# A change to a kernel

A Trainium2 kernel in raw Bass. Each change is traced through the code before it is run; then its result is given, and at the end why.

## The inputs

From the reference program:

~~~python
kernel_name = 'mk_gnn_ffn_d4_gnn_r32_c1dbd3'
~~~

The reference program's inputs, by name, type and shape:

~~~text
x: float32 [3125, 256]
src: int32 [50000]
dst: int32 [50000]
edge_type_6: int32 [50000]
edge_type_64: int32 [50000]
L0_gnn_query_emb: float32 [256]
L0_gnn_Wq: float32 [256, 256]
L0_gnn_bq: float32 [256]
L0_gnn_Wk: float32 [256, 256]
L0_gnn_bk: float32 [256]
L0_gnn_Wv: float32 [256, 256]
L0_gnn_bv: float32 [256]
L0_gnn_rel_w: float32 [64, 64]
L0_gnn_Wo: float32 [256, 256]
L0_gnn_bo: float32 [256]
L0_gnn_gamma: float32 [256]
L0_gnn_beta: float32 [256]
L0_ffn_router_w: float32 [8, 256]
L0_ffn_w1: float32 [8, 256, 256]
L0_ffn_b1: float32 [8, 256]
L0_ffn_w2: float32 [8, 256, 256]
L0_ffn_b2: float32 [8, 256]
L1_gnn_W: float32 [6, 256, 256]
L1_gnn_b: float32 [6, 256]
L1_gnn_in_proj_w: float32 [768, 256]
L1_gnn_in_proj_b: float32 [768]
L1_gnn_attn_out_w: float32 [256, 256]
L1_gnn_attn_out_b: float32 [256]
L1_gnn_proj_w: float32 [256, 256]
L1_gnn_proj_b: float32 [256]
L1_ffn_Wr: float32 [256, 8]
L1_ffn_br: float32 [8]
L1_ffn_ln_g: float32 [8, 256]
L1_ffn_ln_b: float32 [8, 256]
L1_ffn_W1: float32 [8, 256, 1024]
L1_ffn_b1: float32 [8, 1024]
L1_ffn_W2: float32 [8, 1024, 256]
L1_ffn_b2: float32 [8, 256]
L2_gnn_W: float32 [256, 256]
L2_gnn_b: float32 [256]
L2_ffn_Wr: float32 [256, 8]
L2_ffn_br: float32 [8]
L2_ffn_W1: float32 [8, 256, 256]
L2_ffn_b1: float32 [8, 256]
L2_ffn_g1: float32 [8, 256]
L2_ffn_be1: float32 [8, 256]
L2_ffn_m1: float32 [8, 256]
L2_ffn_v1: float32 [8, 256]
L2_ffn_W2: float32 [8, 256, 256]
L2_ffn_b2: float32 [8, 256]
L2_ffn_g2: float32 [8, 256]
L2_ffn_be2: float32 [8, 256]
L2_ffn_m2: float32 [8, 256]
L2_ffn_v2: float32 [8, 256]
L2_ffn_Wo: float32 [8, 256, 256]
L2_ffn_bo: float32 [8, 256]
L3_gnn_W: float32 [256, 256]
L3_gnn_b: float32 [256]
L3_ffn_sW1: float32 [256, 256]
L3_ffn_sb1: float32 [256]
L3_ffn_sW2: float32 [256, 128]
L3_ffn_sb2: float32 [128]
L3_ffn_sW3: float32 [128, 256]
L3_ffn_sb3: float32 [256]
L3_ffn_eW1: float32 [4, 256, 128]
L3_ffn_eb1: float32 [4, 128]
L3_ffn_eW2: float32 [4, 128, 64]
L3_ffn_eb2: float32 [4, 64]
L3_ffn_eW3: float32 [4, 64, 256]
L3_ffn_eb3: float32 [4, 256]
L3_ffn_gW: float32 [256, 4]
L3_ffn_gb: float32 [4]
~~~

## The kernel

This version passes the check below. Parts that the changes do not touch are left out, as marked.

~~~python
from contextlib import ExitStack
import numpy as np
import concourse.bass as bass
from concourse import mybir
F32 = mybir.dt.float32
I32 = mybir.dt.int32
U32 = mybir.dt.uint32
ALU = mybir.AluOpType
ACT = mybir.ActivationFunctionType
AX = mybir.AxisListType
ds = bass.ds
N = 3125
D = 256
K2 = D // 128
P = 125
T = N // P
# ... lines 17 to 20 left out
CH = 128
NQ = 4
CQ = 98
C = NQ * CQ
REAL = -(-E // CH)
HEADS = 4
HD = D // HEADS
R6 = 6
R64 = 64
WN = 20
NW = -(-N // WN)
WR = R6 * WN
VB = 4
# ... lines 34 to 42 left out
        self.multiplied = ph.sem()
        self.finished = ph.sem()
        self.mixed = ph.sem()
        self.hold = ph.sem()
def round_up(a, b):
    return -(-a // b) * b
VT = round_up(REAL + T - 1, VB)
VW = round_up(REAL + NW - 1, VB)
AHEAD = 3
VT_PAD = round_up(VT + AHEAD * VB, 2)
VW_PAD = round_up(VW + AHEAD * VB, 2)
SLOTS = 4
# ... lines 55 to 63 left out
def tiles_of_batch(engine, tile_of_visit, k, tiles):
    return [engine.value_load(tile_of_visit[0:1, ds(k * VB + i, 1)], min_val=0, max_val=tiles - 1) for i in range(VB)]
class Gather:
    def __init__(self, env, st, ph, table, index_of_visit, batches):
        self.env, self.table, self.index_of_visit, self.batches = env, table, index_of_visit, batches
        self.index = sb(env, st, "index", [128, SLOTS, VB], I32)
        self.rows = sb(env, st, "gathered_rows", [128, SLOTS, VB, D])
        self.indexed = ph.sem()
        self.freed = ph.sem()
        self.hold = ph.sem()
# ... lines 74 to 77 left out
    def scalar(self, act, k, slot):
        act.wait_ge(self.freed, k + 1)
        act.sem_inc(self.hold, 1)
        act.activation(self.index[:, slot, :], self.index_of_visit[:, ds(k * VB, VB)], ACT.Copy).then_inc(self.indexed, 1)
# ... lines 82 to 94 left out
        self.env = env
# ... lines 96 to 98 left out
        self.first = env.phase == 0
        self.used = 0
        env.phase += 1
    def sem(self):
        s = self.set[self.used]
        self.used += 1
        return s
# ... lines 106 to 110 left out
def sb(env, stack, name, shape, dt=F32):
    return stack.enter_context(env.nc.sbuf_tensor(f"{name}_{env.phase}", shape, dt))
def ps(env, stack, name, shape, dt=F32):
    return stack.enter_context(env.nc.psum_tensor(f"{name}_{env.phase}", shape, dt))
def setup_phase(env, a):
    nc = env.nc
    ph = Phase(env)
# ... lines 118 to 122 left out
        before = sb(env, st, "before", [CQ, NQ, 256])
        key = sb(env, st, "key", [128, 2])
# ... lines 125 to 140 left out
        made, step, on_pe, loaded = ph.sem(), ph.sem(), ph.sem(), ph.sem()
# ... lines 142 to 172 left out
                def done(ins):
                    n[0] += 1
                    ins.then_inc(step, 1)
                    v.wait_ge(step, n[0])
# ... lines 177 to 274 left out
def stats_phase(env, x, mean=None, rstd=None):
    nc = env.nc
    mean, rstd = mean or env.mean, rstd or env.rstd
    ph = Phase(env)
# ... lines 279 to 283 left out
        summed, whole, rooted, step = ph.sem(), ph.sem(), ph.sem(), ph.sem()
        with nc.Block() as block:
            @block.sync
            def _(sp):
                ph.clear_other()
            @block.gpsimd
            def _(pool):
                pool.memset(eps[:], 1e-5).then_inc(whole, 1)
# ... lines 292 to 303 left out
            def _(act):
                act.wait_ge(whole, 2)
                act.activation(std[:], mv[:, :, 1:2].rearrange("p t o -> p (t o)"), ACT.Sqrt,
                               bias=eps[:]).then_inc(rooted, 1)
def norm_phase(env):
    ph = Phase(env)
    step = ph.sem()
    with env.nc.Block() as block:
        @block.sync
        def _(sp):
            ph.clear_other()
        @block.vector
        def _(v):
            v.tensor_tensor(env.normed[:], env.x[:], env.mean[:].unsqueeze(2).to_broadcast([P, T, D]),
                            ALU.subtract).then_inc(step, 1)
            v.wait_ge(step, 1)
            v.tensor_tensor(env.normed[:], env.normed[:], env.rstd[:].unsqueeze(2).to_broadcast([P, T, D]),
                            ALU.mult).then_inc(step, 1)
def project_phase(env, w, bias, cols, kind, out_table=None):
    nc = env.nc
    ph = Phase(env)
    banks = -(-cols // 512)
    with ExitStack() as st:
# ... lines 327 to 330 left out
        rows = sb(env, st, "rows", [P, GT, cols])
        query = sb(env, st, "query", [128, K2])
        query_s = sb(env, st, "query_s", [128, K2])
        turned = ps(env, st, "turned", [128, 2, K2 * 256])
        prod = ps(env, st, "prod", [128, 2, banks, 512])
        w_landed, query_scaled = ph.sem(), ph.sem()
        normed_ready, transposed, x_t_ready, multiplied = ph.sem(), ph.sem(), ph.sem(), ph.sem()
# ... lines 338 to 340 left out
        with nc.Block() as block:
# ... lines 342 to 361 left out
            def _(v):
# ... lines 363 to 366 left out
                with v.Fori(0, G) as g:
# ... lines 368 to 374 left out
                    for i in range(GT):
                        t = g * GT + i
                        v.wait_ge(multiplied, t + 1 + GT)
                        for b in range(banks):
                            s = slice(b * 512, min(cols, b * 512 + 512))
                            here = prod[0:P, i % 2, b, 0:s.stop - s.start]
                            if bias is None:
                                ins = v.tensor_copy(rows[:, i, s], here)
                            else:
                                ins = v.tensor_tensor(rows[:, i, s], here, bias_bc[:, s], ALU.add)
# ... lines 385 to 419 left out
            def _(act):
# ... lines 421 to 423 left out
                with act.Fori(0, G) as g:
                    for i in range(GT):
# ... lines 426 to 428 left out
                        if kind == "qkv":
                            for k in range(K2):
                                ins = act.activation(x_t[:, i, k, :], turned[:, i % 2, k * P:(k + 1) * P],
                                                     ACT.Identity, bias=query_s[:, k:k + 1])
                            ins.then_inc(x_t_ready, 1)
                        else:
                            act.activation(x_t[:, i].rearrange("p k n -> p (k n)"), turned[:, i % 2, 0:K2 * P],
                                           ACT.Copy).then_inc(x_t_ready, 1)
def make_hits(v, env, out, key_of_edge, width, k):
    return v.tensor_tensor(out, env.iota[:, 0:width].unsqueeze(1).to_broadcast([128, VB, width]),
                           key_of_edge[:, ds(k * VB, VB)].unsqueeze(2).to_broadcast([128, VB, width]), ALU.is_equal)
def score_phase(env):
    nc = env.nc
    ph = Phase(env)
    batches = VT // VB
    with ExitStack() as st:
        rel_raw = sb(env, st, "rel_raw", [R64, HD])
        rel_w = sb(env, st, "rel_w", [R64, HD])
        gather = Gather(env, st, ph, env.k_table, env.src_of_visit, batches)
        hit = sb(env, st, "hit", [128, SLOTS, VB, 128])
        hit_type = sb(env, st, "hit_type", [128, SLOTS, VB, R64])
        hit_t = sb(env, st, "hit_t", [128, SLOTS, VB * 128])
# ... lines 451 to 453 left out
        ps_hit = ps(env, st, "ps_hit", [128, VB * 128])
# ... lines 455 to 458 left out
        hits_made, turned, turned_copied, multiplied, q_copied, summed, scored = [ph.sem() for _ in range(7)]
        with nc.Block() as block:
            @block.sync
            def _(sp):
                ph.clear_other()
                sp.dma_start(rel_raw[:], env.a["L0_gnn_rel_w"]).then_inc(rel_landed, 16)
            @block.gpsimd
            def _(pool):
                gather.gpsimd(pool)
            @block.vector
            def _(v):
                v.wait_ge(rel_landed, 16)
                v.tensor_scalar(rel_w[:], rel_raw[:], 0.2, None, ALU.mult).then_inc(rel_scaled, 1)
                v.sem_inc(gather.freed, SLOTS)
                v.sem_inc(scored, 2)
                v.memset(env.scores[:, VT:VT_PAD, :], 0.0)
                def hits(k, slot):
                    make_hits(v, env, hit[:, slot], env.rel_dst, 128, k)
                    make_hits(v, env, hit_type[:, slot], env.type64, R64, k).then_inc(hits_made, 1)
                hits(0, 0)
                hits(1, 1)
                def one_batch(k, slot, lap):
                    v.wait_ge(turned, k + 1)
                    hits(k + 2, (slot + 2) % SLOTS)
                    gather.wait(v, slot, lap)
                    v.wait_ge(multiplied, k + 1)
                    k_rows = gather.rows[:, slot].rearrange("p v (h d) -> p v h d", h=HEADS)
                    rel = ps_rel[:, slot % 2, 0:VB * HD].rearrange("p (v d) -> p v d", v=VB)
                    v.tensor_tensor(terms[:].rearrange("p v (h d) -> p v h d", h=HEADS), k_rows,
                                    rel.unsqueeze(2).to_broadcast([128, VB, HEADS, HD]), ALU.add).then_inc(gather.freed, 1)
                    v.wait_ge(gather.freed, k + (1 + SLOTS))
                    v.wait_ge(q_copied, k + (1 + SLOTS))
                    v.tensor_tensor(terms[:], terms[:], q_rows[:, slot], ALU.mult).then_inc(summed, 1)
                    v.wait_ge(summed, k + 1)
                    v.tensor_reduce(env.scores[:, ds(k * VB, VB), :], terms[:].rearrange("p v (h d) -> p v h d", h=HEADS),
                                    AX.X, ALU.add).then_inc(scored, 1)
# ... lines 495 to 497 left out
            def _(pe):
                pe.wait_ge(rel_scaled, 1)
                def turn(k, slot):
                    pe.wait_ge(hits_made, k + 1)
                    pe.wait_ge(turned_copied, k + 1)
                    for i in range(VB):
                        pe.transpose(ps_hit[:, i * 128:(i + 1) * 128], hit[:, slot, i, :], env.ident[:])
                        mm = pe.transpose(ps_type[0:R64, i * 128:(i + 1) * 128], hit_type[:, slot, i, :], env.ident[:])
                    mm.then_inc(turned, 1)
                turn(0, 0)
                def one_batch(k, slot, lap):
                    turn(k + 1, (slot + 1) % SLOTS)
                    pe.wait_ge(turned_copied, k + 1 + 1)
                    pe.wait_ge(q_copied, k + (1 + SLOTS - 2))
                    pe.wait_ge(scored, k + 1)
                    for i in range(VB):
                        tile = pe.value_load(env.tile_of_visit[0:1, ds(k * VB + i, 1)], min_val=0, max_val=T - 1)
                        pe.matmul(ps_q[:, slot % 2, i, :], hit_t[0:P, slot, i * 128:(i + 1) * 128],
                                  env.q[:, ds(tile, 1), :].rearrange("p o d -> p (o d)"), start=True, stop=True)
                        mm = pe.matmul(ps_rel[:, slot % 2, i * HD:(i + 1) * HD], type_t[:, slot, i * 128:(i + 1) * 128],
                                       rel_w[:], start=True, stop=True)
                    mm.then_inc(multiplied, 1)
                batch_loop(pe, batches, 0, one_batch)
            @block.scalar
            def _(act):
                act.sem_inc(turned_copied, 1)
                act.sem_inc(q_copied, SLOTS)
                def copy(k, slot):
                    if not isinstance(k, int) or k >= SLOTS:
                        act.wait_ge(multiplied, k - (SLOTS - 1))
                    act.wait_ge(turned, k + 1)
                    act.activation(hit_t[:, slot], ps_hit[:], ACT.Copy)
                    act.activation(type_t[:, slot], ps_type[0:R64, :], ACT.Copy).then_inc(turned_copied, 1)
                for k in range(2):
                    gather.scalar(act, k, k)
                copy(0, 0)
                def one_batch(k, slot, lap):
                    gather.scalar(act, k + 2, (slot + 2) % SLOTS)
                    copy(k + 1, (slot + 1) % SLOTS)
                    act.wait_ge(multiplied, k + 1)
                    if not isinstance(k, int) or k >= SLOTS:
# ... lines 539 to 624 stand in the diff
    ph = Phase(env)
    batches = VT // VB
# ... lines 627 to 739 stand in the diff
    with ExitStack() as st:
        w_sb = sb(env, st, "w_sb", [128, K2, D])
        bias_bc = sb(env, st, "bias_bc", [P, D])
        rden = sb(env, st, "rden", [P, T, HEADS])
        alone = sb(env, st, "alone", [P, T])
        degree = sb(env, st, "degree", [P, 2, T])
        root = sb(env, st, "root", [P, 2, T])
        v_own = sb(env, st, "v_own", [P, T, D])
        msg = sb(env, st, "msg", [P, GT, D])
        msg_t = sb(env, st, "msg_t", [128, GT, K2 * P])
        turned_ps = ps(env, st, "turned_ps", [128, 2, 512])
        prod = ps(env, st, "prod", [128, 2, 512])
        w_landed, step, rooted, scaled, msg_ready = [ph.sem() for _ in range(5)]
        transposed, copied, multiplied, added, own = [ph.sem() for _ in range(5)]
        with nc.Block() as block:
            @block.sync
            def _(sp):
                ph.clear_other()
                sp.dma_start(w_sb[:], env.a["L0_gnn_Wo"].rearrange("(k p) n -> p k n", p=128)).then_inc(w_landed, 16)
                sp.dma_start(bias_bc[:], env.row("L0_gnn_bo").to_broadcast([P, D])).then_inc(w_landed, 16)
                sp.dma_start(v_own[:], env.v_table.rearrange("(t p) d -> p t d", p=P)).then_inc(w_landed, 16)
            @block.vector
            def _(v):
                deg = env.sums[:, :, D + HEADS:D + HEADS + 1].rearrange("p t o -> p (t o)")
                v.tensor_scalar(rden[:], env.sums[:, :, D:D + HEADS], 1e-30, None, ALU.max).then_inc(step, 1)
# ... lines 765 to 775 left out
                with v.Fori(0, G) as g:
# ... lines 777 to 787 left out
                    for i in range(GT):
                        t = g * GT + i
                        here = env.sums[:, ds(t, 1), 0:D].rearrange("p o d -> p (o d)")
# ... lines 791 to 797 left out
                        v.wait_ge(multiplied, t + 1 + GT)
                        v.tensor_tensor(here, prod[0:P, i % 2, 0:D], own_t, ALU.add).then_inc(added, 1)
            @block.tensor
            def _(pe):
                pe.sem_inc(transposed, GT)
                pe.sem_inc(multiplied, GT)
                pe.wait_ge(w_landed, 48)
                with pe.Fori(0, G) as g:
# ... lines 806 to 813 left out
                    for i in range(GT):
# ... lines 815 to 820 left out
                        mm.then_inc(multiplied, 1)
            @block.scalar
            def _(act):
# ... lines 824 to 826 left out
                with act.Fori(0, G) as g:
                    for i in range(GT):
                        t = g * GT + i
                        act.wait_ge(multiplied, t + 1)
                        act.wait_ge(transposed, t + 1 + GT)
                        act.activation(msg_t[:, i, :], turned_ps[:, i % 2, 0:K2 * P], ACT.Copy).then_inc(copied, 1)
def affine_phase(env):
    nc = env.nc
    ph = Phase(env)
# ... lines 836 to 838 left out
        landed, step = ph.sem(), ph.sem()
        with nc.Block() as block:
            @block.sync
            def _(sp):
                ph.clear_other()
                sp.dma_start(gamma[:], env.row("L0_gnn_gamma").to_broadcast([P, D])).then_inc(landed, 16)
                sp.dma_start(beta[:], env.row("L0_gnn_beta").to_broadcast([P, D])).then_inc(landed, 16)
# ... lines 846 to 864 left out
    ph = Phase(env)
# ... lines 866 to 868 left out
        def _(sp):
            ph.clear_other()
            sp.dma_start(env.out.rearrange("(t p) d -> p t d", p=P), env.x[:]).then_inc(stored, 16)
            sp.wait_ge(stored, 16)
def router_phase(env, kind):
    nc = env.nc
    ph = Phase(env)
# ... lines 876 to 882 left out
    with ExitStack() as st:
# ... lines 884 to 906 left out
        landed, normed_ready, transposed, copied, kept, multiplied, added, own_added = [ph.sem() for _ in range(8)]
        step, exped, gated, gate_ready, gate_turned, gate_copied, biased, bias_added, hold = [ph.sem() for _ in range(9)]
        zeroed, zeros_stored = ph.sem(), ph.sem()
        loads = 2 + (b is not None) + (shared_bias is not None)
        with nc.Block() as block:
# ... lines 912 to 927 left out
            def _(pool):
                if kind == "L0":
                    pool.memset(zeros[:], 0.0).then_inc(zeroed, 1)
            @block.vector
            def _(v):
                v.wait_ge(landed, 16 * loads)
                v.sem_inc(added, 2)
                with v.Fori(0, G) as g:
# ... lines 936 to 953 left out
                    for i in range(GT):
                        t = g * GT + i
                        v.wait_ge(multiplied, t + 1 + GT)
                        here = logits[:, ds(t, 1), :].rearrange("p o e -> p (o e)")
# ... lines 958 to 962 left out
                def done(ins):
                    n[0] += 1
                    ins.then_inc(step, 1)
                    v.wait_ge(step, n[0])
# ... lines 967 to 1084 left out
UNIT = 256
UT = UNIT // 128
# ... lines 1087 to 1091 left out
        self.env, self.count_ps, ne = env, count_ps, 8
# ... lines 1093 to 1101 left out
        self.end = [sb(env, st, f"end{j}", [P, ne]) for j in range(2)]
        self.slot = sb(env, st, "slot", [P, 2, T])
# ... lines 1104 to 1107 left out
        env, cols = self.env, T * self.ne
# ... lines 1109 to 1114 left out
        env, ne = self.env, self.ne
# ... lines 1116 to 1126 left out
        now, step = 0, 1
# ... lines 1128 to 1132 left out
        upto = self.sum[now]
# ... lines 1134 to 1139 left out
        at, step = 0, 1
# ... lines 1141 to 1145 left out
        end = self.end[at]
# ... lines 1147 to 1156 left out
        for c, one in enumerate((one_a, one_b)):
# ... lines 1158 to 1162 left out
    ph = Phase(env)
# ... lines 1164 to 1172 left out
        rows = sb(env, st, "rows", [128, n_slots, UT, D])
# ... lines 1174 to 1182 left out
        turned, x_ready, multiplied, activated, finished, copied, used = [ph.sem() for _ in range(7)]
# ... lines 1184 to 1237 left out
                def turn(j, s, lap):
                    pe.wait_ge(landed[s], lap * (16 * loads) + 16 * loads)
                    for c in range(UT):
                        for k in range(K2):
                            mm = pe.transpose(turn_ps[:, k * UNIT + c * 128:k * UNIT + (c + 1) * 128],
                                              rows[:, s, c, k * 128:(k + 1) * 128], env.ident[:])
                    mm.then_inc(turned, 1)
# ... lines 1245 to 1313 left out
        self.env, self.layers, self.w_last, self.k_last, self.ring, self.s = env, layers, w_last, k_last, ring, s
        self.pieces = hidden_pieces(layers)
    def tensor(self, pe, x_cols, first, tiles, hidden_ps, out_ps, offset=0):
        s, j, before = self.s, 0, 0
# ... lines 1318 to 1334 left out
        last = self.layers[-1]
# ... lines 1336 to 1348 left out
    def scalar(self, act, column, first, hidden_ps, offset=0):
# ... lines 1350 to 1369 left out
    ph = Phase(env)
# ... lines 1371 to 1447 left out
                def done(ins):
                    n[0] += 1
                    ins.then_inc(folded, 1)
                    v.wait_ge(folded, n[0])
# ... lines 1452 to 1457 left out
                    done(v.tensor_tensor(shift, shift, raw["be" + j][:], ALU.add))
# ... lines 1459 to 1467 left out
    ph = Phase(env)
    batches = visits // VB
    with ExitStack() as st:
        gather = Gather(env, st, ph, table, index_of_visit, batches)
        hit = sb(env, st, "hit", [128, SLOTS, VB, rows])
        sum_ps = ps(env, st, "sum_ps", [128, SLOTS, VB, D])
        cleared, hits_made, summed = [ph.sem() for _ in range(3)]
        with nc.Block() as block:
            @block.sync
            def _(sp):
                ph.clear_other()
            @block.gpsimd
            def _(pool):
                pool.memset(sums[:], 0.0).then_inc(cleared, 1)
                gather.gpsimd(pool)
            @block.scalar
            def _(act):
                batch_loop(act, batches, 0, lambda k, slot, lap: gather.scalar(act, k, slot))
# ... lines 1486 to 1491 left out
                def one_batch(k, slot, lap):
                    make_hits(v, env, hit[:, (slot + 2) % SLOTS], key_of_edge, rows, k + 2).then_inc(hits_made, 1)
                    v.wait_ge(gather.freed, k + (1 + SLOTS))
                    for i in range(VB):
                        tile = v.value_load(tile_of_visit[0:1, ds(k * VB + i, 1)], min_val=0, max_val=tiles - 1)
                        v.wait_ge(summed, k * VB + (i + SLOTS * VB))
                        here = sums[:, ds(tile, 1), :].rearrange("p o c -> p (o c)")
                        v.tensor_tensor(here, here, sum_ps[0:rows, slot, i, :], ALU.add).then_inc(summed, 1)
# ... lines 1500 to 1503 left out
                def one_batch(k, slot, lap):
                    pe.wait_ge(hits_made, k + 1)
                    pe.wait_ge(summed, k * VB + VB)
                    gather.wait(pe, slot, lap)
                    for i in range(VB):
                        mm = pe.matmul(sum_ps[0:rows, slot, i, :], hit[:, slot, i, 0:rows], gather.rows[:, slot, i, :],
                                       start=True, stop=True)
                    mm.then_inc(gather.freed, 1)
                batch_loop(pe, batches, 0, one_batch)
def move_phase(env, to_dram):
    ph = Phase(env)
# ... lines 1515 to 1517 left out
        def _(sp):
            ph.clear_other()
            rows = env.x_table.rearrange("(t p) d -> p t d", p=P)
            if to_dram:
                sp.dma_start(rows, env.x[:]).then_inc(moved, 16)
            else:
                sp.dma_start(env.x[:], rows).then_inc(moved, 16)
            sp.wait_ge(moved, 16)
WB = 2
NWP = round_up(NW, 2 * WB)
def relation_attention_phase(env):
    nc = env.nc
    ph = Phase(env)
    a = env.a
    M = WB * WR
    batches = NWP // WB
# ... lines 1534 to 1543 left out
        score = sb(env, st, "score", [WR, 2, WB * HEADS, WR])
# ... lines 1545 to 1547 left out
        weight = sb(env, st, "weight", [WR, WB * HEADS * WN])
# ... lines 1549 to 1552 left out
        score_ps = ps(env, st, "score_ps", [128, WB, 512])
        weight_ps = ps(env, st, "weight_ps", [128, 512])
        o_ps = ps(env, st, "o_ps", [128, 512])
        landed, taken, turned, turned_copied, projected, qk_out, v_out = [ph.sem() for _ in range(7)]
        scored, masked, topped, lowered, exped, summed, inverted, chosen = [ph.sem() for _ in range(8)]
        weighed, weights_out, attended, o_out, stored, hold = [ph.sem() for _ in range(6)]
# ... lines 1559 to 1591 left out
                def turn(k):
                    pe.wait_ge(taken, k + 1)
                    pe.wait_ge(turned_copied, k + 1)
                    for c in range(K2):
                        for j in range(WB):
                            mm = pe.transpose(turn_ps[:, (c * WB + j) * WR:(c * WB + j + 1) * WR],
                                              s_rows[:, j, c * 128:(c + 1) * 128], env.ident[0:WR, 0:WR])
                    mm.then_inc(turned, 1)
# ... lines 1600 to 1736 left out
def relation_output_phase(env):
    nc = env.nc
    ph = Phase(env)
    a = env.a
    with ExitStack() as st:
# ... lines 1742 to 1752 left out
        w_landed, turned, turned_copied, mixed, h_out, projected, added, biased, normed_made = [ph.sem() for _ in range(9)]
        o_landed = [ph.sem() for _ in range(GT)]
        with nc.Block() as block:
# ... lines 1756 to 1824 left out
            def _(act):
# ... lines 1826 to 1828 left out
                with act.Fori(0, G) as g:
# ... lines 1830 to 1834 left out
                    for i in range(GT):
# ... lines 1836 to 1838 left out
                        for m in range(K2):
                            ins = act.activation(h_t[:, i, m * P:(m + 1) * P], h_ps[:, i % 2, m * P:(m + 1) * P],
                                                 ACT.Identity, bias=out_b[:, m:m + 1])
                        ins.then_inc(h_out, 1)
def spread_phase(env, kind):
    nc = env.nc
    ph = Phase(env)
    with ExitStack() as st:
        own = sb(env, st, "own", [P, T, D]) if kind == "L3" else None
        bias_bc = sb(env, st, "bias_bc", [P, D])
        landed, step = ph.sem(), ph.sem()
        with nc.Block() as block:
            @block.sync
            def _(sp):
                ph.clear_other()
                if kind == "L3":
                    sp.dma_start(own[:], env.k_table.rearrange("(t p) d -> p t d", p=P)).then_inc(landed, 16)
                    sp.dma_start(bias_bc[:], env.row("L3_gnn_b").to_broadcast([P, D])).then_inc(landed, 16)
            @block.vector
            def _(v):
                n = [0]
                def done(ins):
                    n[0] += 1
                    ins.then_inc(step, 1)
                    v.wait_ge(step, n[0])
                y, x = env.node_sums[:], env.x[:]
                scale = (env.norm2 if kind == "L2" else env.norm3)[:].unsqueeze(2).to_broadcast([P, T, D])
# ... lines 1866 to 1875 left out
    ph = Phase(env)
# ... lines 1877 to 1889 left out
        for which, e, d1, d2 in sizes:
# ... lines 1891 to 1907 left out
            def _(sp):
                ph.clear_other()
                for tile, src in loads:
                    sp.dma_start(tile[:], src).then_inc(landed, 16)
            @block.tensor
            def _(pe):
                pe.wait_ge(landed, 16 * len(loads))
                with pe.Fori(0, G) as g:
                    for n, x in enumerate(experts):
                        x.tensor(pe, lambda k, lo, size: env.x_t[:, k, ds(g * GN + lo, size)], g * total + firsts[n],
                                 g * (5 * GT) + n * GT, hidden_ps, out_ps, firsts[n])
            @block.scalar
            def _(act):
                act.wait_ge(landed, 16 * len(loads))
                act.sem_inc(sems.activated, ring)
                with act.Fori(0, G) as g:
                    for n, x in enumerate(experts):
                        x.scalar(act, g, g * total + firsts[n], hidden_ps, firsts[n])
            @block.vector
            def _(v):
                v.sem_inc(sems.mixed, 5)
                with v.Fori(0, G) as g:
                    for n, x in enumerate(experts):
                        x.vector(v, lambda t: env.ones[0:P, 0:1] if n == 0 else
                                 env.gates[:, ds(t, 1), n - 1:n].rearrange("p o e -> p (o e)"),
                                 g * (5 * GT) + n * GT, g, out_ps)
def routing_buffers(env, st):
    env.gates = sb(env, st, "gates", [P, T, 8])
    env.rows = sb(env, st, "rows_all", [P, T, D])
    env.gate_of_choice = sb(env, st, "gate_of_choice", [P, 2, T])
    env.slots = sb(env, st, "slots", [P, 2, T], I32)
    env.expert_of_unit = sb(env, st, "expert_of_unit", [1, UNITS], I32)
def build(nc, a, out, stop=99):
    env = Env(nc, a, out)
    with ExitStack() as st:
        env.sem_sets = [[st.enter_context(nc.semaphore(f"set{s}_{i}")) for i in range(24)] for s in range(2)]
        env.gathered = [st.enter_context(nc.semaphore(f"gathered_{s}")) for s in range(SLOTS)]
        env.gathered_base = [0] * SLOTS
        env.scattered = st.enter_context(nc.semaphore("scattered"))
        env.scatter_base = 0
        env.mean = sb(env, st, "mean", [P, T])
        env.rstd = sb(env, st, "rstd", [P, T])
        env.mean2 = sb(env, st, "mean2", [P, T])
        env.rstd2 = sb(env, st, "rstd2", [P, T])
        env.norm2 = sb(env, st, "norm2", [P, T])
        env.norm3 = sb(env, st, "norm3", [P, T])
        env.ident = sb(env, st, "ident", [128, 128])
        env.ones = sb(env, st, "ones", [128, 128])
        env.iota = sb(env, st, "iota", [128, VW_PAD])
        env.part = sb(env, st, "part", [128, 1])
        env.tile_of_visit = sb(env, st, "tile_of_visit", [1, VT_PAD], I32)
        env.window_of_visit = sb(env, st, "window_of_visit", [1, VW_PAD], I32)
        env.src_of_visit = sb(env, st, "src_of_visit", [128, VT_PAD], I32)
        env.message_of_visit = sb(env, st, "message_of_visit", [128, VW_PAD], I32)
        env.rel_dst = sb(env, st, "rel_dst", [128, VT_PAD])
        env.type64 = sb(env, st, "type64", [128, VT_PAD])
        env.row_of_edge = sb(env, st, "row_of_edge", [128, VW_PAD])
        env.k_table = nc.dram_tensor("k_table", (N, D), F32).ap()
        env.v_table = nc.dram_tensor("v_table", (N, D), F32).ap()
        env.x_table = nc.dram_tensor("x_table", (N, D), F32).ap()
        env.o_table = nc.dram_tensor("o_table", (NWP * WN, D), F32).ap()
        env.x_slots = nc.dram_tensor("x_slots", (SLOT_ROWS, D), F32).ap()
        env.y_slots = nc.dram_tensor("y_slots", (SLOT_ROWS, D), F32).ap()
        env.messages = nc.dram_tensor("messages", (N * R6, D), F32).ap()
        x_stack = ExitStack()
        env.x = sb(env, x_stack, "x", [P, T, D])
        setup_phase(env, a)
# ... lines 1975 to 1988 stand in the diff
            affine_phase(env)
        if stop == 0:
            store_phase(env)
            x_stack.close()
            return
        stats_phase(env, env.x)
        with ExitStack() as f0:
            routing_buffers(env, f0)
            router_phase(env, "L0")
# ... lines 1998 to 2003 left out
        project_phase(env, a["L1_gnn_W"].rearrange("(k p) n -> p k n", p=128),
                      env.row("L1_gnn_b").to_broadcast([P, R6 * D]), R6 * D, "plain",
# ... lines 2006 to 2013 left out
        env.x = sb(env, x_stack, "x", [P, T, D])
# ... lines 2015 to 2086 left out
~~~

## The check

Each version is built for the chip and then run in the instruction-level simulator with its race detector on. The run must end, and the outputs must be finite and agree with the reference within bounds. A version can fail by a data race, a semaphore race, a deadlock, NaN or inf, wrong values, a read of memory that it has not written, or a refusal by the build. The simulator fills memory that was never written with NaN and refuses most reads of bytes that still belong to an earlier tile.

## Change 1, to the kernel above

~~~diff
--- before.py
+++ after.py
@@ -539,86 +539,126 @@
                         act.wait_ge(scored, k + (1 + 2 - SLOTS))
                     act.activation(q_rows[:, slot], ps_q[:, slot % 2], ACT.Copy).then_inc(q_copied, 1)
                 batch_loop(act, batches, SLOTS, one_batch)
-def peak_phase(env):
+RUNS = 32
+SPAN = VT // RUNS
+BIG = 1e30
+def weights_phase(env):
     nc = env.nc
     ph = Phase(env)
+    rows = HEADS * RUNS
+    length = SPAN * 128
+    groups = [(i, min(4, SPAN - i)) for i in range(0, SPAN, 4)]
     with ExitStack() as st:
-        low = sb(env, st, "low", [128, HEADS])
-        low_h = sb(env, st, "low_h", [HEADS, 1])
-        low_diag = sb(env, st, "low_diag", [HEADS, HEADS])
-        low_bc = sb(env, st, "low_bc", [128, HEADS])
-        hit = sb(env, st, "hit", [128, SLOTS, VB, 128])
-        masked = sb(env, st, "masked", [128, SLOTS, VB * HEADS, 128])
-        peak = sb(env, st, "peak", [P, VB * HEADS])
-        ps_masked = ps(env, st, "ps_masked", [128, 2, VB, 512])
-        ps_low = ps_masked[:, 0, 0, :]
-        step, low_turned, hits_made, masked_made, turned, reduced, merged, zeroed, hold = [ph.sem() for _ in range(9)]
-        batches = VT // VB
+        key = sb(env, st, "key", [rows, length])
+        score = sb(env, st, "score", [rows, length])
+        gap = sb(env, st, "gap", [rows, length + 1])
+        ahead = sb(env, st, "ahead", [rows, length])
+        back = sb(env, st, "back", [rows, length])
+        edge = sb(env, st, "edge", [rows, 5])
+        line = sb(env, st, "line", [1, 5, rows])
+        joined = sb(env, st, "joined", [1, rows])
+        link = sb(env, st, "link", [1, 2, rows])
+        upto = sb(env, st, "upto", [1, 2, rows])
+        carry = sb(env, st, "carry", [1, 2, rows])
+        start = sb(env, st, "start", [rows, 2])
+        score_ps = ps(env, st, "score_ps", [128, len(groups), 512])
+        key_ps = ps(env, st, "key_ps", [128, len(groups), 512])
+        turned, key_out, score_out, step, lined, carried = [ph.sem() for _ in range(6)]
+        lowered, weighed, back_turned = [ph.sem() for _ in range(3)]
+        assert VT % RUNS == 0
+        def of_runs(ap):
+            return ap[:, 0:VT, :].rearrange("p (r i) h -> p i h r", i=SPAN)
         with nc.Block() as block:
             @block.sync
             def _(sp):
                 ph.clear_other()
-            @block.gpsimd
-            def _(pool):
-                pool.memset(env.peaks[:], 0.0).then_inc(zeroed, 1)
-                pool.wait_ge(step, 5)
-                def one_batch(k, slot, lap):
-                    pool.wait_ge(hits_made, k + 1)
-                    pool.wait_ge(turned, k + 1)
-                    pool.sem_inc(hold, 1)
-                    pool.tensor_tensor(masked[:, slot].rearrange("p (v h) n -> p v h n", v=VB),
-                                       hit[:, slot].unsqueeze(2).to_broadcast([128, VB, HEADS, 128]),
-                                       env.scores[:, ds(k * VB, VB), :].unsqueeze(3).to_broadcast([128, VB, HEADS, 128]),
-                                       ALU.mult).then_inc(masked_made, 1)
-                batch_loop(pool, batches, 0, one_batch)
+            @block.tensor
+            def _(pe):
+                scores = of_runs(env.scores)
+                keys = env.rel_dst[:, 0:VT].rearrange("p (r i) -> p i r", i=SPAN)
+                for g, (lo, n) in enumerate(groups):
+                    for i in range(lo, lo + n):
+                        pe.transpose(key_ps[:, g, (i - lo) * 128:(i - lo + 1) * 128],
+                                     keys[:, i, :].unsqueeze(1).to_broadcast([128, HEADS, RUNS]), env.ident[:])
+                        mm = pe.transpose(score_ps[:, g, (i - lo) * 128:(i - lo + 1) * 128], scores[:, i], env.ident[:])
+                    mm.then_inc(turned, 1)
+                pe.wait_ge(step, 5)
+                pe.wait_ge(key_out, len(groups))
+                pe.wait_ge(score_out, len(groups))
+                for j in range(5):
+                    mm = pe.transpose(key_ps[0:1, j // 4, (j % 4) * 128:(j % 4 + 1) * 128], edge[:, j:j + 1], env.ident[:])
+                mm.then_inc(lined, 1)
+                pe.wait_ge(step, 14)
+                for j in range(2):
+                    mm = pe.transpose(key_ps[:, 2, j:j + 1], carry[:, j, :], env.ident[0:1, 0:1])
+                mm.then_inc(carried, 1)
+                for g, (lo, n) in enumerate(groups):
+                    pe.wait_ge(weighed, g + 1)
+                    for i in range(lo, lo + n):
+                        mm = pe.transpose(score_ps[:, g, (i - lo) * 128:(i - lo + 1) * 128],
+                                          score[:, i * 128:(i + 1) * 128], env.ident[:])
+                    mm.then_inc(back_turned, 1)
+            @block.scalar
+            def _(act):
+                for g, (lo, n) in enumerate(groups):
+                    act.wait_ge(turned, g + 1)
+                    act.activation(score[:, lo * 128:(lo + n) * 128], score_ps[:, g, 0:n * 128], ACT.Copy).then_inc(score_out, 1)
+                for g, (lo, n) in enumerate(groups):
+                    s = slice(lo * 128, (lo + n) * 128)
+                    act.wait_ge(lowered, g + 1)
+                    act.activation(score[:, s], ahead[:, s], ACT.Exp, scale=HD ** -0.5).then_inc(weighed, 1)
             @block.vector
             def _(v):
-                v.tensor_reduce(low[:], env.scores[:, 0:VT, :].rearrange("p v h -> p h v"), AX.X,
-                                ALU.min).then_inc(step, 1)
-                v.wait_ge(low_turned, 1)
-                v.tensor_reduce(low_h[:], ps_low[0:HEADS, 0:128], AX.X, ALU.min).then_inc(step, 1)
-                v.wait_ge(step, 2)
-                v.tensor_scalar(low_diag[:], env.ident[0:HEADS, 0:HEADS], low_h[:], None, ALU.mult).then_inc(step, 1)
-                v.wait_ge(low_turned, 2)
-                v.tensor_copy(low_bc[:], ps_low[:, 128:128 + HEADS]).then_inc(step, 1)
-                v.wait_ge(step, 4)
-                v.tensor_tensor(env.scores[:, 0:VT, :], env.scores[:, 0:VT, :],
-                                low_bc[:].unsqueeze(1).to_broadcast([128, VT, HEADS]), ALU.subtract).then_inc(step, 1)
-                for k in range(AHEAD):
-                    make_hits(v, env, hit[:, k], env.rel_dst, 128, k).then_inc(hits_made, 1)
-                v.wait_ge(zeroed, 1)
-                v.sem_inc(reduced, 2)
-                v.sem_inc(merged, 1)
-                def one_batch(k, slot, lap):
-                    v.wait_ge(turned, k + (1 + SLOTS))
-                    v.wait_ge(merged, k * VB + 1)
-                    v.tensor_reduce(peak[:], ps_masked[0:P, slot % 2].rearrange("p v (h e) -> p (v h) e", h=HEADS),
-                                    AX.X, ALU.max).then_inc(reduced, 1)
-                    make_hits(v, env, hit[:, (slot + AHEAD) % SLOTS], env.rel_dst, 128, k + AHEAD).then_inc(hits_made, 1)
-                    tiles = tiles_of_batch(v, env.tile_of_visit, k, T)
-                    v.wait_ge(reduced, k + (1 + 2))
-                    for i in range(VB):
-                        here = env.peaks[:, ds(tiles[i], 1), :].rearrange("p o h -> p (o h)")
-                        v.tensor_tensor(here, here, peak[:, i * HEADS:(i + 1) * HEADS], ALU.max).then_inc(merged, 1)
-                        if i < VB - 1:
-                            v.wait_ge(merged, k * VB + (i + 1 + 1))
-                batch_loop(v, batches, 0, one_batch)
-            @block.tensor
-            def _(pe):
-                pe.sem_inc(turned, SLOTS)
-                pe.wait_ge(step, 1)
-                pe.transpose(ps_low[0:HEADS, 0:128], low[:], env.ident[:]).then_inc(low_turned, 1)
-                pe.wait_ge(step, 3)
-                pe.matmul(ps_low[:, 128:128 + HEADS], env.ones[0:HEADS, :], low_diag[:], start=True,
-                          stop=True).then_inc(low_turned, 1)
-                def one_batch(k, slot, lap):
-                    pe.wait_ge(masked_made, k + 1)
-                    pe.wait_ge(reduced, k + 1)
-                    for i in range(VB * HEADS):
-                        mm = pe.transpose(ps_masked[:, slot % 2, i // HEADS, (i % HEADS) * 128:(i % HEADS + 1) * 128],
-                                          masked[:, slot, i, :], env.ident[:])
-                    mm.then_inc(turned, 1)
-                batch_loop(pe, batches, 0, one_batch)
+                n_step = [0]
+                def done(ins):
+                    n_step[0] += 1
+                    ins.then_inc(step, 1)
+                    v.wait_ge(step, n_step[0])
+                for g, (lo, n) in enumerate(groups):
+                    v.wait_ge(turned, g + 1)
+                    v.tensor_copy(key[:, lo * 128:(lo + n) * 128], key_ps[:, g, 0:n * 128]).then_inc(key_out, 1)
+                v.wait_ge(key_out, len(groups))
+                done(v.memset(gap[:], 0.0))
+                done(v.tensor_tensor(gap[:, 1:length], key[:, 1:length], key[:, 0:length - 1], ALU.is_equal))
+                done(v.tensor_scalar(gap[:, 1:length], gap[:, 1:length], -1.0, BIG, ALU.add, ALU.mult))
+                v.tensor_reduce(edge[:, 0:1], gap[:], AX.X, ALU.min)
+                v.tensor_copy(edge[:, 1:2], key[:, 0:1])
+                v.tensor_copy(edge[:, 2:3], key[:, length - 1:length])
+                v.wait_ge(score_out, len(groups))
+                v.tensor_tensor_scan(ahead[:], gap[:, 0:length], score[:], -BIG, ALU.add, ALU.max)
+                done(v.tensor_tensor_scan(back[:, ::-1], gap[:, length:0:-1], score[:, ::-1], -BIG, ALU.add, ALU.max))
+                v.tensor_copy(edge[:, 3:4], ahead[:, length - 1:length])
+                done(v.tensor_copy(edge[:, 4:5], back[:, 0:1]))
+                v.wait_ge(lined, 1)
+                done(v.tensor_copy(line[:, 0:4, :].rearrange("p j r -> p (j r)"), key_ps[0:1, 0, :]))
+                done(v.tensor_copy(line[:, 4, :], key_ps[0:1, 1, 0:128]))
+                one, first, last = line[:, 0, :], line[:, 1, :], line[:, 2, :]
+                done(v.memset(joined[:], -BIG))
+                runs = joined[:].rearrange("p (h r) -> p h r", h=HEADS)
+                done(v.tensor_tensor(runs[:, :, 1:RUNS], first.rearrange("p (h r) -> p h r", h=HEADS)[:, :, 1:RUNS],
+                                     last.rearrange("p (h r) -> p h r", h=HEADS)[:, :, 0:RUNS - 1], ALU.is_equal))
+                done(v.tensor_scalar(runs[:, :, 1:RUNS], runs[:, :, 1:RUNS], -1.0, BIG, ALU.add, ALU.mult))
+                v.memset(link[:], -BIG)
+                v.memset(carry[:], -BIG)
+                done(v.tensor_tensor(link[:, 0, :], joined[:], one, ALU.add))
+                done(v.tensor_tensor(link[:, 1, 0:rows - 1], joined[:, 1:rows], one[:, 0:rows - 1], ALU.add))
+                v.tensor_tensor_scan(upto[:, 0, :], link[:, 0, :], line[:, 3, :], -BIG, ALU.add, ALU.max)
+                done(v.tensor_tensor_scan(upto[:, 1, ::-1], link[:, 1, ::-1], line[:, 4, ::-1], -BIG, ALU.add, ALU.max))
+                v.tensor_tensor(carry[:, 0, 1:rows], upto[:, 0, 0:rows - 1], joined[:, 1:rows], ALU.add)
+                done(v.tensor_tensor(carry[:, 1, 0:rows - 1], upto[:, 1, 1:rows], joined[:, 1:rows], ALU.add))
+                v.wait_ge(carried, 1)
+                done(v.tensor_copy(start[:], key_ps[:, 2, 0:2]))
+                v.tensor_tensor_scan(ahead[:], gap[:, 0:length], score[:], start[:, 0:1], ALU.add, ALU.max)
+                done(v.tensor_tensor_scan(back[:, ::-1], gap[:, length:0:-1], score[:, ::-1], start[:, 1:2], ALU.add, ALU.max))
+                done(v.tensor_tensor(back[:], ahead[:], back[:], ALU.max))
+                for g, (lo, n) in enumerate(groups):
+                    s = slice(lo * 128, (lo + n) * 128)
+                    v.tensor_tensor(ahead[:, s], score[:, s], back[:, s], ALU.subtract).then_inc(lowered, 1)
+                weights = of_runs(env.scores)
+                for g, (lo, n) in enumerate(groups):
+                    v.wait_ge(back_turned, g + 1)
+                    v.tensor_copy(weights[:, lo:lo + n], score_ps[:, g, 0:n * 128].rearrange(
+                        "p (i h r) -> p i h r", i=n, h=HEADS))
 VC = D + HEADS + 1
 def attend_phase(env):
     nc = env.nc
@@ -627,113 +667,66 @@
     with ExitStack() as st:
         gather = Gather(env, st, ph, env.v_table, env.src_of_visit, batches)
         hit = sb(env, st, "hit", [128, SLOTS, VB, 128])
-        hit_t = sb(env, st, "hit_t", [128, SLOTS, VB * 128])
-        below = sb(env, st, "below", [128, SLOTS, VB, HEADS])
-        weight = sb(env, st, "weight", [128, SLOTS, VB, HEADS])
         summand = sb(env, st, "summand", [128, SLOTS, VB, VC])
-        ps_hit = ps(env, st, "ps_hit", [128, VB * 128])
-        ps_peak = ps(env, st, "ps_peak", [128, VB, HEADS])
-        ps_sum = ps(env, st, "ps_sum", [128, VB, 512])
-        cleared, hits_made, turned, turned_copied, peaks_out, lowered, clipped, weighed = [ph.sem() for _ in range(8)]
-        multiplied, summed = ph.sem(), ph.sem()
+        odd_sums = sb(env, st, "odd_sums", [P, T, VC])
+        sum_of = [env.sums, odd_sums]
+        ps_sum = ps(env, st, "ps_sum", [128, 2, VB, 512])
+        cleared, hits_made, multiplied, summed = [ph.sem() for _ in range(4)]
         with nc.Block() as block:
             @block.sync
             def _(sp):
                 ph.clear_other()
             @block.gpsimd
             def _(pool):
-                pool.memset(env.sums[:], 0.0).then_inc(cleared, 1)
                 pool.memset(summand[:], 1.0).then_inc(cleared, 1)
                 gather.gpsimd(pool)
             @block.vector
             def _(v):
-                def lower(k, slot):
-                    v.wait_ge(peaks_out, k + 1)
-                    v.tensor_tensor(below[:, slot], env.scores[:, ds(k * VB, VB), :], ps_peak[:],
-                                    ALU.subtract).then_inc(lowered, 1)
-                    v.wait_ge(lowered, k + 1)
-                    v.tensor_scalar(below[:, slot], below[:, slot], 0.0, None, ALU.min).then_inc(clipped, 1)
-                def add(k, tiles):
+                def add(k, slot, tiles):
                     for i in range(VB):
-                        v.wait_ge(summed, k * VB + (i + VB))
-                        here = env.sums[:, ds(tiles[i], 1), :].rearrange("p o c -> p (o c)")
-                        v.tensor_tensor(here, here, ps_sum[0:P, i, 0:VC], ALU.add).then_inc(summed, 1)
-                v.wait_ge(cleared, 2)
+                        v.wait_ge(summed, k * VB + (i + VB - 1))
+                        here = sum_of[i % 2][:, ds(tiles[i], 1), :].rearrange("p o c -> p (o c)")
+                        v.tensor_tensor(here, here, ps_sum[0:P, slot % 2, i, 0:VC], ALU.add).then_inc(summed, 1)
+                v.memset(env.sums[:], 0.0).then_inc(cleared, 1)
+                v.memset(odd_sums[:], 0.0).then_inc(cleared, 1)
+                v.wait_ge(cleared, 3)
                 v.sem_inc(gather.freed, SLOTS)
                 v.sem_inc(summed, VB)
                 for k in range(AHEAD):
                     make_hits(v, env, hit[:, k], env.rel_dst, 128, k).then_inc(hits_made, 1)
-                lower(0, 0)
                 def one_batch(k, slot, lap):
-                    lower(k + 1, (slot + 1) % SLOTS)
                     gather.wait(v, slot, lap)
-                    v.wait_ge(weighed, k + 1)
                     v.tensor_tensor(summand[:, slot, :, 0:D].rearrange("p v (h d) -> p v h d", h=HEADS),
                                     gather.rows[:, slot].rearrange("p v (h d) -> p v h d", h=HEADS),
-                                    weight[:, slot].unsqueeze(3).to_broadcast([128, VB, HEADS, HD]), ALU.mult)
-                    v.tensor_copy(summand[:, slot, :, D:D + HEADS], weight[:, slot]).then_inc(gather.freed, 1)
+                                    env.scores[:, ds(k * VB, VB), :].unsqueeze(3).to_broadcast([128, VB, HEADS, HD]), ALU.mult)
+                    v.tensor_copy(summand[:, slot, :, D:D + HEADS], env.scores[:, ds(k * VB, VB), :]).then_inc(gather.freed, 1)
                     before = not isinstance(k, int) or k > 0
                     if before:
                         tiles = tiles_of_batch(v, env.tile_of_visit, k - 1, T)
-                        v.wait_ge(multiplied, k * VB)
+                        v.wait_ge(multiplied, k)
                     make_hits(v, env, hit[:, (slot + AHEAD) % SLOTS], env.rel_dst, 128, k + AHEAD).then_inc(hits_made, 1)
                     if before:
-                        add(k - 1, tiles)
+                        add(k - 1, (slot + SLOTS - 1) % SLOTS, tiles)
                 batch_loop(v, batches, 1, one_batch)
-                v.wait_ge(multiplied, batches * VB)
-                add(batches - 1, tiles_of_batch(v, env.tile_of_visit, batches - 1, T))
+                v.wait_ge(multiplied, batches)
+                add(batches - 1, (batches - 1) % SLOTS, tiles_of_batch(v, env.tile_of_visit, batches - 1, T))
+                v.wait_ge(summed, batches * VB + VB)
+                v.tensor_tensor(env.sums[:], env.sums[:], odd_sums[:], ALU.add)
             @block.tensor
             def _(pe):
-                def turn(k, slot):
+                def one_batch(k, slot, lap):
                     pe.wait_ge(hits_made, k + 1)
-                    pe.wait_ge(turned_copied, k + 1)
+                    pe.wait_ge(gather.freed, k + (1 + SLOTS))
+                    if not isinstance(k, int) or k >= 2:
+                        pe.wait_ge(summed, (k - 1) * VB + VB)
                     for i in range(VB):
-                        mm = pe.transpose(ps_hit[:, i * 128:(i + 1) * 128], hit[:, slot, i, :], env.ident[:])
-                    mm.then_inc(turned, 1)
-                def peaks(k, slot):
-                    tiles = tiles_of_batch(pe, env.tile_of_visit, k, T)
-                    pe.wait_ge(turned_copied, k + 1 + 1)
-                    if not isinstance(k, int) or k > 0:
-                        pe.wait_ge(lowered, k)
-                    for i in range(VB):
-                        mm = pe.matmul(ps_peak[:, i, :], hit_t[0:P, slot, i * 128:(i + 1) * 128],
-                                       env.peaks[:, ds(tiles[i], 1), :].rearrange("p o h -> p (o h)"), start=True, stop=True)
-                    mm.then_inc(peaks_out, 1)
-                turn(0, 0)
-                peaks(0, 0)
-                turn(1, 1)
-                peaks(1, 1)
-                turn(2, 2)
-                def one_batch(k, slot, lap):
-                    peaks(k + 2, (slot + 2) % SLOTS)
-                    pe.wait_ge(gather.freed, k + (1 + SLOTS))
-                    for i in range(VB):
-                        pe.wait_ge(summed, k * VB + (i + 1))
-                        pe.matmul(ps_sum[0:P, i, 0:VC], hit[:, slot, i, 0:P], summand[:, slot, i, :], start=True,
-                                  stop=True).then_inc(multiplied, 1)
-                    turn(k + 3, (slot + 3) % SLOTS)
-                batch_loop(pe, batches, 1, one_batch)
+                        mm = pe.matmul(ps_sum[0:P, slot % 2, i, 0:VC], hit[:, slot, i, 0:P], summand[:, slot, i, :],
+                                       start=True, stop=True)
+                    mm.then_inc(multiplied, 1)
+                batch_loop(pe, batches, SLOTS, one_batch)
             @block.scalar
             def _(act):
-                act.sem_inc(turned_copied, 1)
-                def copy(k, slot):
-                    if not isinstance(k, int) or k >= SLOTS:
-                        act.wait_ge(peaks_out, k - (SLOTS - 1))
-                    act.wait_ge(turned, k + 1)
-                    act.activation(hit_t[:, slot], ps_hit[:], ACT.Copy).then_inc(turned_copied, 1)
-                def weigh(k, slot):
-                    act.wait_ge(clipped, k + 1)
-                    act.wait_ge(gather.freed, k + 1)
-                    act.activation(weight[:, slot], below[:, slot], ACT.Exp, scale=HD ** -0.5).then_inc(weighed, 1)
-                for k in range(3):
-                    gather.scalar(act, k, k)
-                    copy(k, k)
-                weigh(0, 0)
-                def one_batch(k, slot, lap):
-                    weigh(k + 1, (slot + 1) % SLOTS)
-                    gather.scalar(act, k + 3, (slot + 3) % SLOTS)
-                    copy(k + 3, (slot + 3) % SLOTS)
-                batch_loop(act, batches, SLOTS, one_batch)
+                batch_loop(act, batches, 0, lambda k, slot, lap: gather.scalar(act, k, slot))
 def message_phase(env):
     nc = env.nc
     ph = Phase(env)
@@ -1975,14 +1968,13 @@
         stats_phase(env, env.x)
         with ExitStack() as l0:
             env.sums = sb(env, l0, "sums", [P, T, VC])
-            env.peaks = sb(env, l0, "peaks", [P, T, HEADS])
             env.scores = sb(env, l0, "scores", [128, VT_PAD, HEADS])
             with ExitStack() as sq:
                 env.q = sb(env, sq, "q", [P, T, D])
                 project_phase(env, a["qkv_w"].rearrange("(k p) n -> p k n", p=128),
                               env.row("qkv_b").to_broadcast([P, 3 * D]), 3 * D, "qkv")
                 score_phase(env)
-            peak_phase(env)
+            weights_phase(env)
             attend_phase(env)
             message_phase(env)
             stats_phase(env, env.sums[:, :, 0:D])
~~~

### Trace

1. Inventory, in the diff's order.
 - `peak_phase` goes and `weights_phase` comes. It has SBUF buffers `key`, `score`, `gap`, `ahead`, `back`, `edge`, `line`, `joined`, `link`, `upto`, `carry` and `start`, PSUM buffers `score_ps` and `key_ps`, and nine semaphores. It rewrites `env.scores[:, 0:VT]` in place.
 - `attend_phase` drops `hit_t`, `below`, `weight`, `ps_hit`, `ps_peak` and their semaphores. It adds `odd_sums`, gives `ps_sum` two halves, moves the memset of `env.sums` to Vector, and counts `multiplied` per batch.
 - In `build`, `env.peaks` goes and the call is renamed.

2. Shapes. The definition of E is left out. `C` = 392 suggests REAL near 391, so VT = round_up(391 + 24, 4) = 416, SPAN = 13, rows = 128, length = 1664. Groups are (0,4), (4,4), (8,4), (12,1). Each PSUM tensor then takes four banks, eight in all. `key_ps[:, 2, ...]` exists because there are four groups. In attend, `ps_sum` is 2*4*2 KiB = 16 KiB, all eight banks. Can that fit? The unchanged `sum_ps` [128, SLOTS, VB, D] is also 16 KiB, so no PSUM tensor outlives a phase.

3. Space. The five long rows cost about 6.7 KB each, 33 KB per partition, beside about 33 KB for sums and scores. In attend, `odd_sums` adds 26 KB while `hit_t`, an 8 KB buffer, goes. The full total cannot be formed from the printed lines, and these sizes are small against the limit.

4. First transposes. For i, `keys[:, i, :]` is [128, 32], broadcast to [128, 4, 32], which gives 128 output rows ordered (h, r). `scores[:, i]` is [128, 4, 32] with steps 1 and 52, in the same order. Dim 0 stays the partition, as the Trainium skill's SBUF page demands. Whether the builder accepts a three-dimensional input here cannot be read from the printed lines; the element counts match. Group g fills bank g of both tensors before `turned` reaches g+1. Vector reads the key bank and Scalar the score bank, while PE is on g+1 or later. No bank is shared.

5. Vector's `done` count. Memset of gap is 1, is_equal 2, add/mult 3, the scan into `back` 4, the copy into `edge[:, 4:5]` 5. PE waits for step 5, and also `key_out` 4 and `score_out` 4. Are edge columns 0 to 3, written without increments, covered? They precede increment 5 on Vector's strict FIFO, and the PSUM page says an increment on an engine instruction fires at its completion. The read of `ahead[:, length - 1:length]` comes after the wait for 4, behind the scan into `ahead`. `gap` and `key` are read only after their waits.

6. Later counts. line 0:4 is 6, line 4 is 7, joined memset 8, is_equal 9, scaling 10, link 0 is 11, link 1 is 12, second upto scan 13, second carry 14. PE's `pe.wait_ge(step, 14)` is exact. `start` is 15, the second `back` scan 16, the max 17.

7. Suspicion: `v.memset(link[:], -BIG)` has no wait before `link[:, 0, :]` is written. This is write after write on one engine, with the carry memset between. The measured Vector hazards in the Trainium skill are reads of a fresh write, and no read of link occurs before the waits for 11 and 12. The carry memset is settled by 11, long before carry is rewritten. A strict checker objecting here remains a small residue.

8. PSUM reuse. PE's five edge transposes write partition 0 of key banks 0 and 1, after every key copy. Bank 0 receives 4*128 columns and all 512 are read; bank 1 receives 128 and 128 are read. Carry lands in bank 2, columns 0 and 1, read after `carried`. Score banks are rewritten only after `score_out` 4 and `weighed` g+1. Every byte read was written.

9. Scan arithmetic. `gap[j]` is 0 for equal neighbours and -1e30 otherwise; `gap[0]` and `gap[length]` stay 0. Forward: state + gap[j], then max with score[j]. Backward: `gap[:, length:0:-1]` gives indices 1664 down to 1, so back[j] uses gap[j+1]. Both have 1664 elements. Sums of several -1e30 stay finite in fp32.

10. Joining runs. link 0 at r is joined[r] + one[r], with `line[:, 3]` (the last ahead). carry 0 at r is upto[r-1] + joined[r]. link 1 at r is joined[r+1] + one[r], and its entry 127 keeps -BIG. Heads do not leak: joined at the first run of each head stays -BIG. An interior run of a single key has one = 0 and passes the maximum through. The second scans start from the carry and see gap 0 at the edge, as needed.

11. Does the maximum cover each destination's edges? That needs equal destinations to be adjacent in visit order. The order in setup is left out and cannot be traced. The REAL + T - 1 visits for tiles of 125, beside REAL + NW - 1 for windows of 20, are consistent with one order by destination. back is at least score in any case, so the exponent is at most 0 and no overflow follows. An accidental merge only shifts a segment by a constant.

12. Write-back. Scalar overwrites `score[:, s]` after `lowered` g+1; Vector then reads only other groups' slices. PE turns group g after `weighed`. Vector copies [128, n, 4, 32] into scores with steps 4, 1 and 52. PE's original reads of scores ended before `turned` 4. For g = 3, n = 1, 128 columns. Columns from VT on are not read by attend's batches.

13. Attend, start. `cleared` gets 1 from Pool and 2 from Vector, and Vector waits for all 3, so no subset satisfies it. `freed` gets 4 and `summed` 4. Columns 0:D and D:D+4 of summand are rewritten per batch; the ones column stays.

14. PE loop. k = 0 and 1 use the fresh halves. k = 2 waits for summed 8 = 4 + the four adds of batch 0. k = 50 waits for 200 = 4 + 4*49, so batch 48 is drained. The peel of SLOTS keeps k an integer for the unguarded trips. Vector adds k-1 after `multiplied` k, from half (slot + 3) % 2, the half PE used. The last add waits for 104.

15. Add order. Before add (k, i) the count issued is 4k + i + 4, and the wait asks for 4k + i + 3. One add may be in flight, and it targets the other array because parity alternates, across batches too (3 then 0). The final merge waits for 104*4 + 4, everything.

16. Reuse and deadlock. hit for k+3 overwrites batch k-1's slot after `multiplied` k. summand slot k+4 is written after the wait for k+3. The gather index and rows follow `freed`, as Scalar's `act.wait_ge(self.freed, k + 1)` says. PE k needs freed by Vector in trip k, before Vector waits for `multiplied` k, which is batch k-1. No cycle appears.

17. Weighing. No certain fault stands. The riskiest new access is scalar's overwrite of `score` under Vector's reading, closed by `act.wait_ge(lowered, g + 1)`. Smaller risks are the unseen sort order, builder acceptance of reversed slices and the broadcast transpose, and the unwaited link memset. The forecast is a pass.

Verdict before the run: it passes the check (chance of passing: 77 in 100).

### Result

The version was refused by the build.

~~~text
AssertionError: matmul: the stationary operand (lhsT) lowers to [[428, 128], [0, 4], [13, 32]], which must be a [K, M] pattern with exactly one free dimension (got 3 dims including the partition dim); slice or rearrange lhsT so its free dims merge (the compiler back end: "RHS AP can only have one free dimension")
  line 2076, in kernel: build(nc, args, out)
  line 1977, in build: weights_phase(env)
  line 575, in weights_phase: @block.tensor
  line 581, in _: pe.transpose(key_ps[:, g, (i - lo) * 128:(i - lo + 1) * 128],
~~~

## Trying a fix

The message says that the stationary operand of the key transpose lowers to [[428, 128], [0, 4], [13, 32]]. There 428 is the `VT_PAD` row of `env.rel_dst`, 0 by 4 the broadcast over `HEADS`, and 13 by 32 the step `SPAN` over `RUNS`. A transpose takes its input as the stationary operand, which may have one free dimension, and steps 0 and 13 cannot merge. Step 4 left this open. `scores[:, i]` has the same slip: 4 heads at step 1, 32 runs at step 52. A repair can supply both inputs as plain 128-column slices. Reordering the view cannot merge the steps, so Vector copies both into `ahead` and `back`, which have the needed 1664 columns and are unused until the scans.

~~~diff
--- before.py
+++ after.py
@@ -565,5 +565,5 @@
         key_ps = ps(env, st, "key_ps", [128, len(groups), 512])
         turned, key_out, score_out, step, lined, carried = [ph.sem() for _ in range(6)]
-        lowered, weighed, back_turned = [ph.sem() for _ in range(3)]
+        lowered, weighed, back_turned, staged = [ph.sem() for _ in range(4)]
         assert VT % RUNS == 0
         def of_runs(ap):
@@ -575,11 +575,11 @@
             @block.tensor
             def _(pe):
-                scores = of_runs(env.scores)
-                keys = env.rel_dst[:, 0:VT].rearrange("p (r i) -> p i r", i=SPAN)
+                pe.wait_ge(staged, 2)
                 for g, (lo, n) in enumerate(groups):
                     for i in range(lo, lo + n):
                         pe.transpose(key_ps[:, g, (i - lo) * 128:(i - lo + 1) * 128],
-                                     keys[:, i, :].unsqueeze(1).to_broadcast([128, HEADS, RUNS]), env.ident[:])
-                        mm = pe.transpose(score_ps[:, g, (i - lo) * 128:(i - lo + 1) * 128], scores[:, i], env.ident[:])
+                                     ahead[:, i * 128:(i + 1) * 128], env.ident[:])
+                        mm = pe.transpose(score_ps[:, g, (i - lo) * 128:(i - lo + 1) * 128],
+                                          back[:, i * 128:(i + 1) * 128], env.ident[:])
                     mm.then_inc(turned, 1)
                 pe.wait_ge(step, 5)
@@ -610,4 +610,9 @@
             @block.vector
             def _(v):
+                keys = env.rel_dst[:, 0:VT].rearrange("p (r i) -> p i r", i=SPAN)
+                v.tensor_copy(ahead[:].rearrange("p (i h r) -> p i h r", i=SPAN, h=HEADS),
+                              keys.unsqueeze(2).to_broadcast([128, SPAN, HEADS, RUNS])).then_inc(staged, 1)
+                v.tensor_copy(back[:].rearrange("p (i h r) -> p i h r", i=SPAN, h=HEADS),
+                              of_runs(env.scores)).then_inc(staged, 1)
                 n_step = [0]
                 def done(ins):
~~~

Each transpose now reads 128 adjacent columns in the order (h, r). PE waits for `staged` 2, and Vector has waited for `turned` 4 before its scans overwrite `ahead` and `back`, so no staged byte is lost. The counts 5 and 14 of `step` stay, and no space is added. The phase uses ten semaphores of its set of 24. What may still be hidden lies later: the reversed scan slices, the unwaited `link` memset, and numerical agreement. A pass is likelier than not. Chance of passing: 75 in 100.

The patched version failed with a data race.

~~~text
RaceCondition: Single-core race (core 0)
WRITE(link_5) without proper synchronization with prior op WRITE(link_5) which is DVE instruction #765, but this WRITE is only synchronized with DVE instructions through #764.
Prior Instruction I-1713 : DVE Memset wait:S[set0_3]>=10 out=[dt.float32@link_5_set:[[256, 1], [1, 256]]] mode=Const constant=4048155338 
Current Instruction I-1715 : DVE TensorTensor out=[dt.float32@link_5_set:[[256, 1], [1, 128]]] in=[dt.float32@joined_5_set:[[128, 1], [1, 128]], dt.float32@line_5_set:[[640, 1], [1, 128]]] op=AluOpType.add  update:S[set0_3]++1
~~~

### A second try, on top of the first

The run shows the first fault gone: the version builds and simulates as far as Vector's join of the runs, where a fault that the refusal hid now shows. The message sets prior instruction I-1713, DVE #765, the memset of `link`, against I-1715, the add into the first 128 of its 256 columns. That add is synchronized only through #764. In the code the last wait before both is for `step` 10; the memsets of `link` and `carry` increment nothing, and the add follows with no wait. Step 7 took engine order as likely enough for this write after write. A repair can put a counted completion between them. Both memsets depend on nothing, so they can stand before the memset of `joined`, whose wait for 8 then covers them and leaves every count unchanged.

~~~diff
--- before.py
+++ after.py
@@ -639,4 +639,6 @@
                 done(v.tensor_copy(line[:, 4, :], key_ps[0:1, 1, 0:128]))
                 one, first, last = line[:, 0, :], line[:, 1, :], line[:, 2, :]
+                v.memset(link[:], -BIG)
+                v.memset(carry[:], -BIG)
                 done(v.memset(joined[:], -BIG))
                 runs = joined[:].rearrange("p (h r) -> p h r", h=HEADS)
@@ -644,6 +646,4 @@
                                      last.rearrange("p (h r) -> p h r", h=HEADS)[:, :, 0:RUNS - 1], ALU.is_equal))
                 done(v.tensor_scalar(runs[:, :, 1:RUNS], runs[:, :, 1:RUNS], -1.0, BIG, ALU.add, ALU.mult))
-                v.memset(link[:], -BIG)
-                v.memset(carry[:], -BIG)
                 done(v.tensor_tensor(link[:, 0, :], joined[:], one, ALU.add))
                 done(v.tensor_tensor(link[:, 1, 0:rows - 1], joined[:, 1:rows], one[:, 0:rows - 1], ALU.add))
~~~

The wait for `step` 8 follows both memsets in Vector's order, so the later writes of `link` and `carry` are synchronized, and 14 still marks the last carry. Other rewrites on Vector, of `ahead`, `back`, `joined`, `summand` and the two sums, each follow a counted wait or a round through PE. What remains open is the numerical result, the later scans and the attend loop, none of which has run yet. A pass is likely. Chance of passing: 82 in 100.

The patched version passed the check.

The run confirms the staging through `ahead` and `back` and the moved memsets together; the patched version was not run on a chip. The patch cures the fault. It gives up the direct reads of `env.scores` and `env.rel_dst`: PE's first transpose waits for both copies. The `carry` move was not tested alone; the wait for 11 already covered it. Instead, `done` round the `link` memset would do, with PE's 14 raised to 15.

## Why change 1 failed

The Trainium skill's TensorE page gives `out = in.T @ identity`, so the data is the stationary operand; the build allows that operand one free dimension. Before the change, PE took slices such as `masked[:, slot, i, :]`, one run of 128.

The second fault has its own rule: the check wants a wait or an explicit drain between two overlapping writes when Vector issues both. A wait covers the instructions up to the one whose increment it counted, so a memset issued after that one is not covered.

On a chip. The build refuses this version, so no program exists and nothing reaches a chip.

The trace in hindsight. Step 4 had the deciding lines in hand. It derived [128, 4, 32] and "steps 1 and 52", then set the matter aside with "Whether the builder accepts a three-dimensional input here cannot be read from the printed lines; the element counts match". A matching count was taken for a legal operand, and step 17 ranked the broadcast transpose among the "Smaller risks".

The limit itself comes from the message, but the code could raise the doubt. Apart from these two calls, every printed transpose passes an input with a single free dimension, such as `hit[:, slot, i, :]` and `edge[:, j:j + 1]`.

Step 7 named the `link` memset and discounted it because no read came before the waits. The run after the first patch showed that the check also orders write after write. Step 7's remark on `carry`, settled by 11, holds. The patched version leaves the counts of steps 5 and 6 as they were, PE's 14 included, and it passed.

To carry over. When a change feeds a rearranged or broadcast view straight into a PE transpose, or into a matmul as its stationary operand, write that operand as step and count pairs and check that its free dimensions merge into one; a transpose's input is its stationary operand. Where two writes on Vector overlap in one Block, look for a counted wait, direct or by way of another engine, or an explicit drain between them, even if nothing reads the buffer in between.
